# A change to a kernel

A Trainium2 kernel in raw Bass. Each change is traced through the code before it is run; then its result is given, and at the end why.

## The inputs

From the reference program:

~~~python
kernel_name = 'mk_gnn_resnorm_d1_gnn_r64_a62aba'
_drawn_inputs = setup_inputs
def setup_inputs(seed: int=0):
    np.random.seed(seed)
    _w = jnp.asarray
    def _rec_inputs():
        import jax
        import jax.numpy as jnp
        _gk = jax.random.key(seed)
        x = -0.0003713 + 1 * jax.random.normal(jax.random.fold_in(_gk, 1), (100000, 128), jnp.float32)
        src = jax.random.randint(jax.random.fold_in(_gk, 2), (50000,), 0, 100000, jnp.int32)
        dst = jnp.minimum((100000 * jax.random.uniform(jax.random.fold_in(_gk, 3), (50000,)) ** 2.0).astype(jnp.int32), 99999)
        _o = jnp.argsort(dst, stable=True)
        src = src[_o]
        dst = dst[_o]
        edge_attr_64 = 0.000155561 + 1.00019 * jax.random.normal(jax.random.fold_in(_gk, 11), (50000, 64), jnp.float32)
        return (x, src, dst, edge_attr_64)
    x, src, dst, edge_attr_64 = _rec_inputs()
    def _L0_gnn_setup():
        import jax, jax.numpy as jnp
        import numpy as np
        N, E, D, ED = (100000, 9375, 128, 64)
        RMS_EPS = 1.1920929e-07
        DEG_POWER = 0.5
        key = jax.random.key(seed)
        ks = jax.random.split(key, 12)
        s = 0.05
        return {'x': jax.random.normal(ks[0], (N, D), jnp.float32), 'edge_index': jax.random.randint(ks[1], (2, E), 0, N, jnp.int32), 'edge_attr': jax.random.normal(ks[2], (E, ED), jnp.float32), 'W1n': jax.random.normal(ks[3], (D, D), jnp.float32) * s, 'b1n': jnp.zeros((D,), jnp.float32), 'W2n': jax.random.normal(ks[4], (D, D), jnp.float32) * s, 'b2n': jnp.zeros((D,), jnp.float32), 'W1e': jax.random.normal(ks[5], (ED, D), jnp.float32) * s, 'b1e': jnp.zeros((D,), jnp.float32), 'W2e': jax.random.normal(ks[6], (D, D), jnp.float32) * s, 'b2e': jnp.zeros((D,), jnp.float32), 'gin_eps': jnp.float32(0.0), 'rms_w': jnp.ones((D,), jnp.float32)}
    _L0_gnn_all = _L0_gnn_setup()
    _L0_gnn_in = {k: v for k, v in _L0_gnn_all.items() if k in ('W1n', 'b1n', 'W2n', 'b2n', 'W1e', 'b1e', 'W2e', 'b2e', 'gin_eps', 'rms_w')}
    del _L0_gnn_all
    return {'x': x, 'src': src, 'dst': dst, 'edge_attr_64': edge_attr_64, 'L0_gnn_W1n': _L0_gnn_in['W1n'], 'L0_gnn_b1n': _L0_gnn_in['b1n'], 'L0_gnn_W2n': _L0_gnn_in['W2n'], 'L0_gnn_b2n': _L0_gnn_in['b2n'], 'L0_gnn_W1e': _L0_gnn_in['W1e'], 'L0_gnn_b1e': _L0_gnn_in['b1e'], 'L0_gnn_W2e': _L0_gnn_in['W2e'], 'L0_gnn_b2e': _L0_gnn_in['b2e'], 'L0_gnn_gin_eps': _L0_gnn_in['gin_eps'], 'L0_gnn_rms_w': _L0_gnn_in['rms_w']}
def setup_inputs(seed=0):
    import zlib
    import numpy as np
    out = dict(_drawn_inputs(seed))
    spreads = {'L0_gnn_b1n': (0.0, 0.413),
     'L0_gnn_b2n': (0.0, 0.1),
     'L0_gnn_b1e': (0.0, 2.0),
     'L0_gnn_b2e': (0.0, 2.0),
     'L0_gnn_rms_w': (1.0, 0.2)}
    factors = {'edge_attr_64': 6.833, 'L0_gnn_W1e': 6.826, 'L0_gnn_W2e': 5.415}
    for name, (base, spread) in spreads.items():
        noise = np.random.default_rng([zlib.crc32(name.encode()), seed]).standard_normal(out[name].shape)
        drawn = base * np.exp(spread * noise) if base else spread * noise
        out[name] = jnp.asarray(drawn.astype(out[name].dtype))
    for name, factor in factors.items():
        out[name] = (out[name] * factor).astype(out[name].dtype)
    return out
~~~

## The kernel

This version passes the check below. Parts that the changes do not touch are left out, as marked.

~~~python
import concourse.bass as bass
from concourse import mybir
from contextlib import ExitStack
class Count:
    def __init__(self, i, per, base):
        self.i, self.per, self.base = i, per, base
    def __add__(self, k):
        return Count(self.i, self.per, self.base + k)
    def __sub__(self, k):
        return Count(self.i, self.per, self.base - k)
    def __mul__(self, k):
        return Count(self.i, self.per * k, self.base * k)
# ... lines 13 to 17 left out
def build(nc, x, src, dst, edge_attr, W1n, b1n, W2n, b2n, W1e, b1e, W2e, b2e, gin_eps, rms_w, out):
    f32 = mybir.dt.float32
    bf16 = mybir.dt.bfloat16
    f16 = mybir.dt.float16
    i32 = mybir.dt.int32
    ALU = mybir.AluOpType
    ACT = mybir.ActivationFunctionType
    P = 128
    N, D = x.shape
    E, ED = edge_attr.shape
    RMS_EPS = 1.1920929e-07
    LN_EPS = 1e-05
    TB = 4
    W = TB * P
    TILES = -(-E // P)
    BATCHES = -(-TILES // TB)
    BATCHES += BATCHES % 2
    FULL = E // P
    REST = E - FULL * P
# ... lines 37 to 43 stand in the diff
    HIGH += HIGH % 2
    HCH = -(-HIGH // P)
    DIGIT = 2048
    assert E < 65504
    NPP = N // P
    NREM = N - NPP * P
    BN = 16
    SPB = BN // TB
    BLOCKS = -(-(NPP + 1) // BN)
    LASTC = NPP - (BLOCKS - 1) * BN
# ... lines 54 to 56 left out
    agg_d = nc.dram_tensor("agg_scratch", (N, D), f32)
    high_d = nc.dram_tensor("src_high_scratch", (CH * P * P,), f16)
    seg_d = nc.dram_tensor("segment_number_scratch", (CH * P * P,), bf16)
    agg_rows = agg_d[:, :]
    with ExitStack() as ctx:
        def sb(name, shape, dt=f32):
            return ctx.enter_context(nc.sbuf_tensor(name, shape, dt))
        def sem(name):
            return ctx.enter_context(nc.semaphore(name))
        def sems(name, n):
            return [sem(f"{name}{i}") for i in range(n)]
        ident = sb("ident", [P, P])
        iota_i = sb("iota_i", [P, HIGH], i32)
        iota_h = sb("iota_h", [P, HIGH], f16)
        gidx_i = sb("gidx_i", [P, CH, P], i32)
        gidx = sb("gidx", [P, CH, P])
        high_i = sb("high_i", [P, HCH], i32)
        high_no = sb("high_no", [P, HCH])
        ones = sb("ones", [P, P])
        ones_b = sb("ones_b", [P, P], bf16)
        xn = sb("xn", [P, XR, BN, D])
        on = sb("on", [P, 2, BN, D])
        w1e = sb("w1e", [ED, D])
        w2e = sb("w2e", [D, D])
        w1n = sb("w1n", [D, D])
        w2n = sb("w2n", [D, D])
        b1e_c = sb("b1e_c", [D, 1])
        b1n_c = sb("b1n_c", [D, 1])
        rms_b = sb("rms_b", [P, D])
        eps1 = sb("eps1", [P, 1])
# ... lines 87 to 98 stand in the diff
        seg_b = sb("seg_b", [P, CH, P], bf16)
        listing = early.enter_context(ExitStack())
        def sb(name, shape, dt=f32):
            return listing.enter_context(nc.sbuf_tensor(name, shape, dt))
        src_r = sb("src_r", [P, CH, P], i32)
        dst_r = sb("dst_r", [P, CH, P], i32)
        nxt_r = sb("nxt_r", [P, CH, P], i32)
        prv_r = sb("prv_r", [P, CH, P], i32)
        hi_r = sb("hi_r", [P, CH, P], i32)
        lo_r = sb("lo_r", [P, CH, P], i32)
        src_hi_r = sb("src_hi_r", [P, CH, P], i32)
        src_lo_r = sb("src_lo_r", [P, CH, P], i32)
        rows = [sb(f"rows{k}", [P, CH, P]) for k in range(COLS)]
        dst_f = sb("dst_f", [P, CH, P])
        nxt_f = sb("nxt_f", [P, CH, P])
        prv_f = sb("prv_f", [P, CH, P])
        new_f = sb("new_f", [P, CH, P])
        fst_f = sb("fst_f", [P, CH, P])
        open_row = sb("open_row", [1, CH * P + 1])
        open_in = sb("open_in", [1, CH * P])
        open_col = sb("open_col", [P, CH])
        listing.close()
# ... lines 121 to 126 stand in the diff
        sums_t = sb("sums_t", [P, HCH, P])
# ... lines 128 to 143 stand in the diff
        same = sb("same", [P, 2, TB, P])
        carry = sb("carry", [P, 2, TB, P])
        sums = sb("sums", [P, 2, D])
        scaled = sb("scaled", [P, 2, TB, D])
        early.close()
        def sb(name, shape, dt=f32):
            return persistent.enter_context(nc.sbuf_tensor(name, shape, dt))
        ag = sb("ag", [P, AR, BN, D])
        comb = sb("comb", [P, 2, TB, D])
        cT = sb("cT", [P, 2, W])
        hn = sb("hn", [P, 2, W])
        res = sb("res", [P, 2, TB, D])
        rw = sb("rw", [P, 4, TB, D])
        yn = sb("yn", [P, 2, TB, D])
        squares = sb("squares", [P, 4, TB - 1, D])
        last_squares = sb("last_squares", [P, 4, D])
# ... lines 160 to 164 left out
        dev = sb("dev", [P, 4, TB, D])
# ... lines 166 to 168 left out
        ps = [ctx.enter_context(nc.psum_tensor(f"bank{i}", [P, 512], f32)) for i in range(8)]
        zero_set = sem("zero_set")
        consts = sem("consts")
        ident_s = sem("ident_s")
        pads_set = sem("pads_set")
# ... lines 174 to 179 stand in the diff
        pchain = sem("pchain")
        lasts_ready = sem("lasts_ready")
# ... lines 182 to 194 stand in the diff
        cnt_ready = sem("cnt_ready")
        cnt_turned = sem("cnt_turned")
        digits_ready = sem("digits_ready")
        high_out = sem("high_out")
        ea_in = sems("ea_in", 2)
        segq_in = sems("segq_in", 2)
        xs_in = sems("xs_in", XS)
        highq_in = sems("highq_in", 2)
        picks_ready = sem("picks_ready")
        counts_picked = sem("counts_picked")
# ... lines 205 to 207 left out
        ds_ready = sem("ds_ready")
# ... lines 209 to 220 left out
        scaled_ready = sem("scaled_ready")
# ... lines 222 to 251 left out
        def at(n):
            return n.value() if isinstance(n, Count) else n
        def need(eng, s, value):
            if not (isinstance(value, int) and value <= 0):
                eng.wait_ge(s, at(value))
        def apart(eng, passed):
            eng.sem_inc(passed, 1)
# ... lines 259 to 273 left out
        ZERO_COLS = 2 * BN
        ZERO_DMAS = -(-NPP // ZERO_COLS) + 1
        ROW_DMAS = 14
        WEIGHTS = 8
        def index_rows(eng, tile, a, off):
            lo = 1 if off < 0 else 0
            n = 0
            if off < 0:
                eng.dma_start(tile[0:1, 0, 1:P], a[0:P - 1].rearrange("(o c) -> o c", o=1)).then_inc(rows_in, 16)
                eng.dma_start(tile[1:P, 0, :], a[P + off:P * P + off].rearrange("(p c) -> p c", c=P)).then_inc(rows_in, 16)
                n += 2
            span = P * P * (CH - 1)
            eng.dma_start(tile[:, lo:CH - 1, :],
                          a[lo * P * P + off:span + off].rearrange("(k p c) -> p k c", p=P, c=P)).then_inc(rows_in, 16)
            more = FULL - P * (CH - 1)
            eng.dma_start(tile[0:more, CH - 1, :],
                          a[span + off:FULL * P + off].rearrange("(p c) -> p c", c=P)).then_inc(rows_in, 16)
            eng.dma_start(tile[more:more + 1, CH - 1, 0:REST - off],
                          a[FULL * P + off:E].rearrange("(o c) -> o c", o=1)).then_inc(rows_in, 16)
            return n + 3
        x_main = x[0:NPP * P, :].rearrange("(p i) d -> p i d", p=P)
        ag_main = agg_d[0:NPP * P, :].rearrange("(p i) d -> p i d", p=P)
        out_main = out[0:NPP * P, :].rearrange("(p i) d -> p i d", p=P)
        @block.sync
        def _(sp):
            sp.wait_ge(pads_set, 4)
            for tile, a, off in ((dst_r, dst, 0), (nxt_r, dst, 1)):
                index_rows(sp, tile, a, off)
            for o, i in ((w1e[:, :], W1e), (w2e[:, :], W2e), (w1n[:, :], W1n), (w2n[:, :], W2n),
                         (b1e_c[:, :], b1e.rearrange("(p o) -> p o", o=1)),
                         (b1n_c[:, :], b1n.rearrange("(p o) -> p o", o=1)),
# ... lines 305 to 312 stand in the diff
            def high_load(b, s):
                need(sp, picks_ready, b - 1)
                apart(sp, sp_passed)
                sp.dma_start(highq[:, s, :],
                             high_d[bass.ds(at(b * W), W)].rearrange("(o c) -> o c", o=1).partition_broadcast(P)
                             ).then_inc(highq_in[s], 16)
            def edge_loads(b, u):
                s = u % 2
                need(sp, eaT_done, b - 1)
                apart(sp, sp_passed)
                if isinstance(b, int) and b * W + W > E:
                    whole = FULL - b * TB
                    sp.dma_start(ea[:, s, 0:whole, :],
                                 edge_attr[b * W:FULL * P, :].rearrange("(j p) d -> p j d", p=P)).then_inc(ea_in[s], 16)
                    sp.dma_start(ea[0:REST, s, whole, :], edge_attr[FULL * P:E, :]).then_inc(ea_in[s], 16)
                else:
                    sp.dma_start(ea[:, s, :, :],
                                 edge_attr[bass.ds(at(b * W), W), :].rearrange("(j p) d -> p j d", p=P)).then_inc(ea_in[s], 16)
                need(sp, masks_ready, b - 1)
                apart(sp, sp_passed)
                sp.dma_start(segq[:, s, :],
                             seg_d[bass.ds(at(b * W), W)].rearrange("(o c) -> o c", o=1).partition_broadcast(P)
# ... lines 335 to 339 left out
            run(sp, BATCHES, 2, edge_loads, peel=2)
            def load_block(tile, slot, whole, view, B, landed):
                if isinstance(B, int) and B == BLOCKS - 1:
                    sp.dma_start(tile[:, slot, 0:LASTC, :], view[:, B * BN:NPP, :]).then_inc(landed, 16)
                    sp.dma_start(tile[0:NREM, slot, LASTC, :], whole[NPP * P:N, :]).then_inc(landed, 16)
                else:
                    sp.dma_start(tile[:, slot, :, :], view[:, bass.ds(at(B * BN), BN), :]).then_inc(landed, 16)
            for B in range(XR):
                load_block(xn, B, x, x_main, B, xn_in[B])
            for s in range(2):
                sp.wait_ge(scattered[s], 16 * TB * (BATCHES // 2))
            def node_block(B, u):
                if live(B, BLOCKS):
                    need(sp, comb_ready, (B - AR + 1) * SPB)
                    load_block(ag, u % AR, agg_d, ag_main, B, ag_in[u % AR])
                    if not isinstance(B, int) or B >= XR:
                        sp.wait_ge(y_ready, at((B - XR + 1) * SPB))
                        load_block(xn, u % XR, x, x_main, B, xn_in[u % XR])
                C, o = B - XR, (u - XR) % 2
                if live(C, BLOCKS):
                    need(sp, fin_ready, (C + 1) * SPB)
                    if isinstance(C, int) and C == BLOCKS - 1:
                        sp.dma_start(out_main[:, C * BN:NPP, :], on[:, o, 0:LASTC, :]).then_inc(out_sent[o], 16)
                        sp.dma_start(out[NPP * P:N, :], on[0:NREM, o, LASTC, :]).then_inc(out_sent[o], 16)
                    else:
                        sp.dma_start(out_main[:, bass.ds(at(C * BN), BN), :], on[:, o, :, :]).then_inc(out_sent[o], 16)
            run(sp, BLOCKS, XR, node_block, tail=XR)
            for o in range(2):
                blocks = len(range(o, BLOCKS, 2))
                sp.wait_ge(out_sent[o], 16 * (blocks + int((BLOCKS - 1) % 2 == o)))
        @block.gpsimd
# ... lines 371 to 377 stand in the diff
                               pattern=[[-1, P]], channel_multiplier=1).then_inc(ident_s, 1)
            pool.iota(iota_i[:, :], pattern=[[1, HIGH]], base=0, channel_multiplier=0).then_inc(consts, 1)
            pool.iota(gidx_i[:, :, :], pattern=[[P * P, CH], [1, P]], base=0, channel_multiplier=P).then_inc(consts, 1)
            pool.iota(high_i[:, :], pattern=[[P, HCH]], base=0, channel_multiplier=1).then_inc(consts, 1)
            pool.memset(ones[:, :], 1.0).then_inc(consts, 1)
# ... lines 383 to 388 stand in the diff
                apart(pool, pool_passed)
                for j in range(TB):
                    pool.indirect_dma_start(out=xs[:, u, j, :], out_offset=None, in_=x,
                                            in_offset=bass.IndirectOffsetOnAxis(ap=gat_i[:, u, j:j + 1], axis=0)
                                            ).then_inc(xs_in[u], 16)
            def scatter(b, u):
                s = u % 2
                if isinstance(b, int) and b == 0:
                    pool.wait_ge(agg_zeroed, ZERO_DMAS * 16)
                pool.wait_ge(sidx_ready, at(b + 1))
                for j in range(TB):
                    pool.wait_ge(scaled_ready, at(b * TB + j + 1))
                    apart(pool, pool_passed)
                    pool.indirect_dma_start(out=agg_rows,
                                            out_offset=bass.IndirectOffsetOnAxis(ap=sca_i[:, u, j:j + 1], axis=0),
                                            in_=scaled[:, s, j, :], in_offset=None,
                                            bounds_check=N - 1, oob_is_err=False).then_inc(scattered[s], 16)
            def gather_scatter(b, u):
                scatter(b, u)
                if live(b + XS, BATCHES):
                    gather(b + XS, u)
            for b in range(XS):
                gather(b, b)
            run(pool, BATCHES, XS, gather_scatter, peel=1)
            def node_step(n, u):
                m, s = n - 5, (u - 5) % 4
                if live(m, STEPS):
                    pool.wait_ge(res_ready, at(m + 1))
                    need(pool, y_ready, m - 3)
                    pool.tensor_tensor(rw[:, s, :, :], res[:, s % 2, :, :],
                                       rms_b[:, :].unsqueeze(1).to_broadcast([P, TB, D]), ALU.mult).then_inc(rw_ready, 1)
                m, s = n - 8, (u - 8) % 4
                if live(m, STEPS):
                    pool.wait_ge(mean_ready, at(m + 1))
                    need(pool, fin_ready, m - 3)
                    pool.tensor_tensor(dev[:, s, :, :], yn[:, s % 2, :, :],
                                       neg_mean[:, s % 2, :].unsqueeze(2).to_broadcast([P, TB, D]),
                                       ALU.add).then_inc(dev_ready, 1)
                m, s = n - 11, (u - 11) % 4
                if live(m, STEPS):
# ... lines 429 to 433 left out
                    pool.tensor_tensor(on[:, o, h:h + TB, :], dev[:, s, :, :],
                                       vrt[:, s % 2, :].unsqueeze(2).to_broadcast([P, TB, D]),
                                       ALU.mult).then_inc(fin_ready, 1)
            run(pool, STEPS, SPB * XR, node_step, tail=11)
        @block.scalar
        def _(act):
            for k, b2 in ((0, b2e), (1, b2n)):
                act.dma_start(bias_f[:, k, :], b2.rearrange("(o d) -> o d", o=1).partition_broadcast(P)
                              ).then_inc(bias_in, 16)
            act.wait_ge(pads_set, 4)
# ... lines 444 to 461 stand in the diff
                s = u % 2
                need(act, counted, b - 1)
                for j in range(TB):
                    act.activation(steps[:, s, j, :], iota_h[:, 0:P], ACT.Sign,
                                   bias=cols[STEP][:, bass.ds(at(b * TB + j), 1)]).then_inc(steps_ready, 1)
            run(act, BATCHES, 2, count_step)
            def tile_out(b, u, j):
                s = u % 2
                t = b * TB + j
# ... lines 471 to 479 stand in the diff
                    act.wait_ge(eaT_done, at(b + 1))
                    need(act, h_done, b - 1)
                    act.activation(eaT[:, s, :], ps[2][0:ED, :], ACT.Copy).then_inc(eaT_ready, 1)
                if live(b - 1, BATCHES):
                    tile_out(b - 1, u - 1, 0)
                if live(b, BATCHES):
                    act.wait_ge(deg_ready, at(b + 1))
                    need(act, masks_ready, b - 1)
                    act.activation(ds[:, s, :], deg[:, s, :], ACT.Sqrt).then_inc(ds_ready, 1)
                    act.wait_ge(h_done, at(b + 1))
                    need(act, m_done, b - 1)
                    act.activation(he[:, s, :], ps[3][:, :], ACT.Relu, bias=b1e_c[:, 0:1]).then_inc(h_ready, 1)
                if live(b - 1, BATCHES):
                    for j in range(1, TB):
                        tile_out(b - 1, u - 1, j)
            run(act, BATCHES, 2, edge_step, tail=1, peel=1)
            def node_step(n, u):
                m, s = n - 7, (u - 7) % 2
                if live(m, STEPS):
                    act.wait_ge(rin_ready, at(m + 1))
                    need(act, y_ready, m - 1)
                    act.activation(rrt[:, s, :], rin[:, s, :], ACT.Sqrt).then_inc(rrt_ready, 1)
                m, s = n - 2, (u - 2) % 2
                if live(m, STEPS):
                    act.wait_ge(cT_done, at(m + 1))
                    need(act, hn_done, m - 1)
                    act.activation(cT[:, s, :], ps[s][:, :], ACT.Copy).then_inc(cT_ready, 1)
                m, s = n - 3, (u - 3) % 2
                if live(m, STEPS):
                    act.wait_ge(hn_done, at(m + 1))
                    need(act, o_done, m - 1)
                    act.activation(hn[:, s, :], ps[2 + s][:, :], ACT.Relu, bias=b1n_c[:, 0:1]).then_inc(hn_ready, 1)
                m, s = n - 11, (u - 11) % 2
                if live(m, STEPS):
                    act.wait_ge(vin_ready, at(m + 1))
                    need(act, fin_ready, m - 1)
                    act.activation(vrt[:, s, :], vin[:, s, :], ACT.Sqrt).then_inc(vrt_ready, 1)
# ... lines 517 to 532 left out
            run(act, STEPS, SPB * XR, node_step, tail=11)
        @block.vector
        def _(dve):
            done = [0]
            def link(ins):
# ... lines 538 to 574 stand in the diff
            link(dve.scalar_tensor_tensor(fst_f[:, :, :], gidx[:, :, :], 1.0, new_f[:, :, :], ALU.add, ALU.mult))
            for k in range(CH):
                dve.tensor_tensor_scan(rows[SEG][:, k, :], ones[:, :], new_f[:, k, :], 0.0, ALU.mult, ALU.add)
                last = dve.tensor_tensor_scan(prv_f[:, k, :], ones[:, :], fst_f[:, k, :], 0.0, ALU.mult, ALU.max)
            link(last)
            last = dve.tensor_copy(seg_b[:, :, :], rows[SEG][:, :, :])
            dve.tensor_copy(open_col[:, :], prv_f[:, :, P - 1]).then_inc(lasts_ready, 1)
# ... lines 582 to 603 stand in the diff
                s = u % 2
                need(dve, counted, b - 1)
                for j in range(TB):
                    dve.tensor_scalar(oh_hi[:, s, j, :], iota_h[:, :], cols[HI][:, bass.ds(at(b * TB + j), 1)], None,
                                      ALU.is_equal).then_inc(high_hot, 1)
            run(dve, BATCHES, 2, count_step)
# ... lines 610 to 615 stand in the diff
            link(dve.tensor_copy(sums_flat[:, 512:HCH * P], ps[5][:, 0:HCH * P - 512]))
            dve.tensor_tensor(cnt2[:, :, 0], sums_t[:, :, 0], sums_t[:, :, P - 1], ALU.add)
            link(dve.tensor_tensor(cnt2[:, :, 1:P], sums_t[:, :, 1:P], sums_t[:, :, 0:P - 1], ALU.subtract))
            link(dve.tensor_scalar(cnt_i[:, :], cnt2[:, :, :].rearrange("p c l -> p (c l)"), 0.5, None, ALU.mult))
# ... lines 620 to 634 stand in the diff
                                                    ps[s][:, j * P:(j + 1) * P], ALU.is_equal, ALU.mult,
                                                    accum_out=deg[:, s, j:j + 1])
                last.then_inc(deg_picked, 1)
                dve.wait_ge(deg_picked, at(b + 1))
                dve.tensor_scalar(deg[:, s, :], deg[:, s, :], 1.0, None, ALU.max).then_inc(deg_floored, 1)
                dve.wait_ge(deg_floored, at(b + 1))
                dve.reciprocal(deg[:, s, :], deg[:, s, :]).then_inc(deg_ready, 1)
            def edge_step(b, u):
                s = u % 2
                need(dve, scattered[s], (b // 2 - XS // 2 + 1) * 16 * TB)
                dve.tensor_copy(sca_i[:, u, :], cols[SCAT][:, bass.ds(at(b * TB), TB)]).then_inc(sidx_ready, 1)
                dve.wait_ge(segq_in[s], at((b // 2 + 1) * 16))
                need(dve, tile_summed, (b - 1) * TB)
                dve.tensor_scalar(carry[:, s, :, :].rearrange("p j c -> p (j c)"), segq[:, s, :], 0.0,
                                  ident[:, P - 1:P], ALU.is_equal, ALU.mult)
                dve.wait_ge(ds_ready, at(b + 1))
                for j in range(TB):
                    last = dve.tensor_scalar(same[:, s, j, :], segq[:, s, j * P:(j + 1) * P],
                                             cols[SEG][:, bass.ds(at(b * TB + j), 1)], ds[:, s, j:j + 1],
                                             ALU.is_equal, ALU.mult)
                last.then_inc(masks_ready, 1)
                if live(b + 2, BATCHES):
                    pick_columns(b + 2, s)
                dve.wait_ge(xs_in[u], at((b // XS + 1) * 16 * TB))
                dve.wait_ge(m_done, at(b + 1))
                dve.tensor_tensor(msg[:, s, :, :].rearrange("p j d -> p (j d)"), ps[4 + s][:, :],
                                  xs[:, u, :, :].rearrange("p j d -> p (j d)"), ALU.add).then_inc(msg_ready, 1)
                if live(b + XS, BATCHES):
                    dve.tensor_copy(gat_i[:, u, :], cols[SRC][:, bass.ds(at((b + XS) * TB), TB)]
# ... lines 664 to 673 stand in the diff
                    dve.wait_ge(res_ready, at(m + 1))
                    need(dve, rin_sum, m - 1)
                    dve.scalar_tensor_tensor(last_squares[:, s, :], res[:, s, TB - 1, :], 1.0, res[:, s, TB - 1, :],
                                             ALU.mult, ALU.mult, accum_out=ssq[:, s, TB - 1:TB]).then_inc(ssq_last, 1)
                m, s, r = n - 10, (u - 10) % 2, (u - 10) % 4
                if live(m, STEPS):
                    dve.wait_ge(dev_ready, at(m + 1))
                    need(dve, vin_sum, m - 1)
                    dve.scalar_tensor_tensor(last_squares[:, 2 + s, :], dev[:, r, TB - 1, :], 1.0, dev[:, r, TB - 1, :],
                                             ALU.mult, ALU.mult, accum_out=var_sum[:, s, TB - 1:TB]
                                             ).then_inc(var_last, 1)
                m, s = n - 7, (u - 7) % 4
                if live(m, STEPS):
# ... lines 687 to 690 left out
                    for j in range(TB):
                        last = dve.scalar_tensor_tensor(yn[:, s % 2, j, :], rw[:, s, j, :], rrt[:, s % 2, j:j + 1],
                                                        xn[:, xsl, h + j, :], ALU.mult, ALU.add,
# ... lines 694 to 696 left out
                if live(m, STEPS):
# ... lines 698 to 700 left out
                    dve.tensor_scalar(rin[:, s, :], ssq[:, s, :], 1.0 / D, RMS_EPS, ALU.mult, ALU.add
                                      ).then_inc(rin_sum, 1)
                m, s = n - 10, (u - 10) % 2
                if live(m, STEPS):
# ... lines 705 to 707 left out
                    dve.tensor_scalar(vin[:, s, :], var_sum[:, s, :], 1.0 / D, LN_EPS, ALU.mult, ALU.add
                                      ).then_inc(vin_sum, 1)
                s = u % 2
                if live(n, STEPS):
# ... lines 712 to 715 left out
                    dve.scalar_tensor_tensor(comb[:, s, :, :], xn[:, xsl, h:h + TB, :], eps1[:, 0:1],
                                             ag[:, asl, h:h + TB, :], ALU.mult, ALU.add).then_inc(comb_ready, 1)
                m, s = n - 6, (u - 6) % 2
                if live(m, STEPS):
                    dve.wait_ge(rin_sum, at(m + 1))
                    dve.reciprocal(rin[:, s, :], rin[:, s, :]).then_inc(rin_ready, 1)
                m, s = n - 10, (u - 10) % 2
                if live(m, STEPS):
                    dve.wait_ge(vin_sum, at(m + 1))
                    dve.reciprocal(vin[:, s, :], vin[:, s, :]).then_inc(vin_ready, 1)
                m, s = n - 7, (u - 7) % 2
                if live(m, STEPS):
                    dve.wait_ge(y_ready, at(m + 1))
                    need(dve, dev_ready, m - 1)
                    dve.tensor_scalar(neg_mean[:, s, :], ysum[:, s, :], -1.0 / D, None,
                                      ALU.mult).then_inc(mean_ready, 1)
                m, s = n - 4, (u - 4) % 2
                if live(m, STEPS):
# ... lines 734 to 737 left out
                    need(dve, rw_ready, m - 1)
                    dve.tensor_tensor(res[:, s, :, :].rearrange("p j d -> p (j d)"), ps[4 + s][:, :],
                                      xn[:, xsl, h:h + TB, :].rearrange("p j d -> p (j d)"),
                                      ALU.add).then_inc(res_ready, 1)
# ... lines 742 to 764 stand in the diff
                    pe.wait_ge(high_hot, at(b * TB + j + 1))
                    pe.wait_ge(steps_ready, at(b * TB + j + 1))
                    first = isinstance(b, int) and b == 0 and j == 0
                    end = isinstance(b, int) and b == BATCHES - 1 and j == TB - 1
                    pe.matmul(ps[0][:, :], steps[:, s, j, :], oh_hi[:, s, j, 0:512], start=first, stop=end)
                    last = pe.matmul(ps[1][:, 0:HIGH - 512], steps[:, s, j, :], oh_hi[:, s, j, 512:HIGH],
# ... lines 771 to 773 left out
            pe.wait_ge(cnt_ready, 1)
            pe.wait_ge(cols_ready, COLS)
            for c in range(HCH):
                last = pe.transpose(ps[4 + c // 4][:, (c % 4) * P:(c % 4 + 1) * P], cnt[:, c * P:(c + 1) * P],
# ... lines 778 to 783 stand in the diff
                    pe.wait_ge(picks_ready, at(b + 1))
                    need(pe, deg_picked, b - 1)
                for c in range(HCH):
                    for d in range(2):
                        last = pe.matmul(ps[s][:, j * P:(j + 1) * P], picks[:, s, c, j * P:(j + 1) * P],
                                         digits[:, d, c * P:(c + 1) * P], start=c + d == 0,
                                         stop=c == HCH - 1 and d == 1)
                if j == TB - 1:
                    last.then_inc(counts_picked, 1)
            def tile_sum(b, u, j):
# ... lines 794 to 798 left out
                need(pe, scaled_ready, t - 1)
                first = isinstance(t, int) and t == 0
                last = pe.matmul(ps[6 + j % 2][:, 0:D], same[:, s, j, :], msg[:, s, j, :], start=True, stop=first)
                if not first:
                    pe.wait_ge(sums_ready, at(t))
                    last = pe.matmul(ps[6 + j % 2][:, 0:D], carry[:, s, j, :], sums[:, (j - 1) % 2, :],
                                     start=False, stop=True)
                last.then_inc(tile_summed, 1)
            def edge_step(b, u):
                s = u % 2
                if live(b, BATCHES):
                    loads = (b // 2 + 1) * 16 + (16 if isinstance(b, int) and b * W + W > E else 0)
# ... lines 811 to 813 left out
                    for j in range(TB):
                        last = pe.transpose(ps[2][0:ED, j * P:(j + 1) * P], ea[:, s, j, :], ident[:, :])
# ... lines 816 to 820 left out
                if live(b, BATCHES):
                    pe.wait_ge(eaT_ready, at(b + 1))
                    need(pe, h_ready, b)
                    pe.matmul(ps[3][:, :], w1e[:, :], eaT[:, s, :], start=True, stop=True).then_inc(h_done, 1)
# ... lines 825 to 828 left out
                if live(b, BATCHES):
                    need(pe, msg_ready, b - 1)
                    pe.matmul(ps[4 + s][:, :], ones_b[:, :], bias[:, 0, :, :].rearrange("p j d -> p (j d)"),
# ... lines 832 to 848 left out
            def node_step(n, u):
# ... lines 850 to 867 left out
                if live(m, STEPS):
                    pe.wait_ge(cT_ready, at(m + 1))
                    need(pe, hn_ready, m - 1)
                    pe.matmul(ps[2 + s][:, :], w1n[:, :], cT[:, s, :], start=True, stop=True).then_inc(hn_done, 1)
# ... lines 872 to 890 left out
~~~

## The check

Each version is built for the chip and then run in the instruction-level simulator with its race detector on. The run must end, and the outputs must be finite and agree with the reference within bounds. A version can fail by a data race, a semaphore race, a deadlock, NaN or inf, wrong values, a read of memory that it has not written, or a refusal by the build. The simulator fills memory that was never written with NaN and refuses most reads of bytes that still belong to an earlier tile. The race detector takes semaphore waits and drains, with what follows from them, as order. Queue order serves between TensorE's matmuls and transposes, except in the row-tile case below; on another engine it does not order a compute instruction's write after an earlier compute instruction's read, whatever the distance. It also counts as data races, when nothing orders them, two engines on one PSUM bank and 32-partition quadrant, reads included; two matmuls from different row tiles of one tiling mode into one bank and quadrant; and two Pool instructions in which different Q7 cores both read or both write the same 16 partitions, the cores being counted from each operand's start partition. A wait on an engine's compute instruction covers its earlier compute instructions. Most reads of SBUF or PSUM bytes last written under another tensor's name are refused, padding included.

## Change 1, to the kernel above

~~~diff
--- before.py
+++ after.py
@@ -37,7 +37,7 @@
     CH = TB
     assert BATCHES * TB <= CH * P and FULL // P == CH - 1
     NO_NODE = 2 * N
-    XS = 18
+    XS = 24
     assert XS % 2 == 0
     SKIP = 1000000.0
     HIGH = -(-N // P)
@@ -87,12 +87,13 @@
         bias_f = sb("bias_f", [P, 2, D])
         bias_r = sb("bias_r", [P, 2, D])
         bias_s = sb("bias_s", [P, 2, D])
+        bias_m = sb("bias_m", [P, 2, D])
         bias_p = sb("bias_p", [P, 2, D], bf16)
         bias = sb("bias", [P, 2, TB, D], bf16)
         persistent, early = ctx, ctx.enter_context(ExitStack())
         def sb(name, shape, dt=f32):
             return early.enter_context(nc.sbuf_tensor(name, shape, dt))
-        HI, STEP, SRC, SCAT, SEG, RDEG, SRC_LO = range(7)
+        HI, STEP, SRC, SRC_LO, SCAT, SEG, LEN = range(7)
         COLS = 7
         cols = [sb(f"cols{k}", [P, CH * P]) for k in range(COLS)]
         high_b = sb("high_b", [P, CH, P], f16)
@@ -121,6 +122,18 @@
         def sb(name, shape, dt=f32):
             return early.enter_context(nc.sbuf_tensor(name, shape, dt))
         xs = sb("xs", [P, XS, TB, D])
+        digits = sb("digits", [P, 2, HCH * P], f16)
+        gat_i = sb("gat_i", [P, XS, TB], i32)
+        sca_i = sb("sca_i", [P, XS, TB], i32)
+        ea = sb("ea", [P, 2, TB, ED])
+        segq = sb("segq", [P, 2, W], bf16)
+        highq = sb("highq", [P, 2, W], f16)
+        picks = sb("picks", [P, 2, HCH, W], f16)
+        deg = sb("deg", [P, 2, 2 * TB])
+        ds = sb("ds", [P, 2, 2 * TB])
+        counting = early.enter_context(ExitStack())
+        def sb(name, shape, dt=f32):
+            return counting.enter_context(nc.sbuf_tensor(name, shape, dt))
         oh_hi = sb("oh_hi", [P, 2, TB, HIGH], f16)
         steps = sb("steps", [P, 2, TB, P], f16)
         cnt = sb("cnt", [P, HCH * P])
@@ -128,16 +141,10 @@
         cnt2 = sb("cnt2", [P, HCH, P])
         cnt_i = sb("cnt_i", [P, HCH * P], i32)
         digit_i = sb("digit_i", [P, 2, HCH * P], i32)
-        digits = sb("digits", [P, 2, HCH * P], f16)
-        gat_i = sb("gat_i", [P, XS, TB], i32)
-        sca_i = sb("sca_i", [P, XS, TB], i32)
-        ea = sb("ea", [P, 2, TB, ED])
-        segq = sb("segq", [P, 2, W], bf16)
-        highq = sb("highq", [P, 2, W], f16)
-        picks = sb("picks", [P, 2, HCH, W], f16)
+        counting.close()
+        def sb(name, shape, dt=f32):
+            return early.enter_context(nc.sbuf_tensor(name, shape, dt))
         picked = sb("picked", [P, 2, TB, P])
-        deg = sb("deg", [P, 2, TB])
-        ds = sb("ds", [P, 2, TB])
         eaT = sb("eaT", [ED, 2, W])
         he = sb("he", [P, 2, W])
         msg = sb("msg", [P, 2, TB, D])
@@ -174,6 +181,7 @@
         rows_in = sem("rows_in")
         wts_in = sem("wts_in")
         bias_in = sem("bias_in")
+        bias_ready = sem("bias_ready")
         agg_zeroed = sem("agg_zeroed")
         dchain = sem("dchain")
         achain = sem("achain")
@@ -182,13 +190,18 @@
         lasts_turned = sem("lasts_turned")
         open_scanned = sem("open_scanned")
         open_turned = sem("open_turned")
-        len_ready = sem("len_ready")
-        rdeg_ready = sem("rdeg_ready")
+        lists_ready = sem("lists_ready")
+        dst_parts_ready = sem("dst_parts_ready")
+        src_parts_ready = sem("src_parts_ready")
+        src_ready = sem("src_ready")
+        high_ready = sem("high_ready")
         rows_ready = sem("rows_ready")
         cols_turned = sem("cols_turned")
         cols_ready = sem("cols_ready")
         seg_out = sem("seg_out")
         iota_set = sem("iota_set")
+        eps_ready = sem("eps_ready")
+        gidx_set = sem("gidx_set")
         high_hot = sem("high_hot")
         steps_ready = sem("steps_ready")
         counted = sem("counted")
@@ -305,8 +318,17 @@
                          (rms_b[:, :], rms_w.rearrange("(o d) -> o d", o=1).partition_broadcast(P)),
                          (eps1[:, :], gin_eps.rearrange("(o d) -> o d", o=1).partition_broadcast(P))):
                 sp.dma_start(o, i).then_inc(wts_in, 16)
+            sp.wait_ge(rows_in, 16 * ROW_DMAS)
+            sp.wait_ge(wts_in, 16 * WEIGHTS)
+            sp.wait_ge(zero_set, 1)
+            for c in range(0, NPP, ZERO_COLS):
+                w = min(ZERO_COLS, NPP - c)
+                sp.dma_start(ag_main[:, c:c + w, :],
+                              on.rearrange("p o i d -> p (o i) d")[:, 0:w, :]).then_inc(agg_zeroed, 16)
+            sp.dma_start(agg_d[NPP * P:N, :], on[0:NREM, 0, 0, :]).then_inc(agg_zeroed, 16)
             sp.wait_ge(rows_ready, 1)
             sp.dma_start(seg_d[:].rearrange("(k p c) -> p k c", p=P, c=P), seg_b[:, :, :]).then_inc(seg_out, 16)
+            sp.wait_ge(high_ready, 1)
             sp.dma_start(high_d[:].rearrange("(k p c) -> p k c", p=P, c=P), high_b[:, :, :]).then_inc(high_out, 16)
             sp.wait_ge(seg_out, 16)
             sp.wait_ge(high_out, 16)
@@ -371,7 +393,6 @@
         def _(pool):
             for t, v in ((dst_r, NO_NODE), (nxt_r, NO_NODE), (prv_r, NO_NODE), (src_r, 0)):
                 pool.memset(t[:, :, :], v).then_inc(pads_set, 1)
-            pool.memset(on[:, :, :, :], 0.0).then_inc(zero_set, 1)
             pool.memset(ident[:, :], 0.0).then_inc(pchain, 1)
             pool.wait_ge(pchain, 1)
             pool.affine_select(out=ident[:, :], in_=ident[:, :], compare_op=ALU.not_equal, fill=1.0, base=0,
@@ -383,6 +404,25 @@
             pool.memset(ones_b[:, :], 1.0).then_inc(consts, 1)
             pool.memset(cnt[:, :], 0.0).then_inc(consts, 1)
             pool.memset(ea[:, :, :, :], 0.0).then_inc(consts, 1)
+            pool.memset(on[:, :, :, :], 0.0).then_inc(zero_set, 1)
+            links = [1]
+            def link(ins):
+                links[0] += 1
+                ins.then_inc(pchain, 1)
+                pool.wait_ge(pchain, links[0])
+            pool.wait_ge(bias_in, 32)
+            pool.wait_ge(ident_s, 1)
+            link(pool.memset(bias_s[:, :, :], 0.0))
+            for k in range(3):
+                link(pool.tensor_copy(bias_p[:, :, :], bias_f[:, :, :]))
+                link(pool.tensor_copy(bias_r[:, :, :], bias_p[:, :, :]))
+                pool.tensor_tensor(bias_f[:, :, :], bias_f[:, :, :], bias_r[:, :, :], ALU.subtract)
+                link(pool.tensor_tensor(bias_m[:, :, :], bias_r[:, :, :],
+                                        ident[:, k:k + 1].unsqueeze(1).to_broadcast([P, 2, D]), ALU.mult))
+                link(pool.tensor_tensor(bias_s[:, :, :], bias_s[:, :, :], bias_m[:, :, :], ALU.add))
+            for j in range(TB):
+                last = pool.tensor_copy(bias[:, :, j, :], bias_s[:, :, :])
+            last.then_inc(bias_ready, 1)
             def gather(b, u):
                 pool.wait_ge(gidx_ready, at(b + 1))
                 need(pool, msg_ready, b - XS + 1)
@@ -444,18 +484,19 @@
             for tile, a, off in ((prv_r, dst, -1), (src_r, src, 0)):
                 index_rows(act, tile, a, off)
             act.wait_ge(rows_in, 16 * ROW_DMAS)
-            act.wait_ge(wts_in, 16 * WEIGHTS)
-            act.wait_ge(zero_set, 1)
-            for c in range(0, NPP, ZERO_COLS):
-                w = min(ZERO_COLS, NPP - c)
-                act.dma_start(ag_main[:, c:c + w, :],
-                              on.rearrange("p o i d -> p (o i) d")[:, 0:w, :]).then_inc(agg_zeroed, 16)
-            act.dma_start(agg_d[NPP * P:N, :], on[0:NREM, 0, 0, :]).then_inc(agg_zeroed, 16)
-            act.wait_ge(len_ready, 1)
-            act.activation(rows[RDEG][:, :, :], rows[RDEG][:, :, :], ACT.Sqrt).then_inc(rdeg_ready, 1)
-            for k in range(COLS):
+            for f, r in ((dst_f, dst_r), (prv_f, prv_r), (nxt_f, nxt_r)):
+                act.activation(f[:, :, :], r[:, :, :], ACT.Copy).then_inc(lists_ready, 1)
+            act.activation(rows[SRC][:, :, :], src_r[:, :, :], ACT.Copy).then_inc(src_ready, 1)
+            def column(k):
                 act.wait_ge(cols_turned, k + 1)
                 act.activation(cols[k][:, :], ps[4 + k % 2][:, :], ACT.Copy).then_inc(cols_ready, 1)
+            column(HI)
+            column(STEP)
+            act.wait_ge(src_parts_ready, 1)
+            act.activation(rows[SRC_LO][:, :, :], src_lo_r[:, :, :], ACT.Copy).then_inc(src_ready, 1)
+            act.activation(high_b[:, :, :], src_hi_r[:, :, :], ACT.Copy).then_inc(high_ready, 1)
+            for k in range(SRC, COLS):
+                column(k)
             act.wait_ge(cols_ready, COLS)
             act.wait_ge(iota_set, 1)
             def count_step(b, u):
@@ -471,9 +512,10 @@
                 act.wait_ge(tile_summed, at(t + 1))
                 act.activation(sums[:, j % 2, :], ps[6 + j % 2][:, 0:D], ACT.Copy).then_inc(sums_ready, 1)
                 if j == 0:
+                    act.wait_ge(ds_ready, at(b + 1))
                     need(act, scattered[s], b // 2 * 16 * TB)
                 act.activation(scaled[:, s, j, :], ps[6 + j % 2][:, 0:D], ACT.Copy,
-                               scale=cols[RDEG][:, bass.ds(at(t), 1)]).then_inc(scaled_ready, 1)
+                               scale=ds[:, s, TB + j:TB + j + 1]).then_inc(scaled_ready, 1)
             def edge_step(b, u):
                 s = u % 2
                 if live(b, BATCHES):
@@ -538,37 +580,19 @@
                 done[0] += 1
                 ins.then_inc(dchain, 1)
                 dve.wait_ge(dchain, done[0])
-            dve.wait_ge(bias_in, 32)
-            dve.wait_ge(ident_s, 1)
-            for k in range(3):
-                link(dve.tensor_copy(bias_p[:, :, :], bias_f[:, :, :]))
-                link(dve.tensor_copy(bias_r[:, :, :], bias_p[:, :, :]))
-                if k == 0:
-                    link(dve.tensor_scalar(bias_s[:, :, :], bias_r[:, :, :], ident[:, k:k + 1], None, ALU.mult))
-                else:
-                    link(dve.scalar_tensor_tensor(bias_s[:, :, :], bias_r[:, :, :], ident[:, k:k + 1],
-                                                  bias_s[:, :, :], ALU.mult, ALU.add))
-                link(dve.tensor_tensor(bias_f[:, :, :], bias_f[:, :, :], bias_r[:, :, :], ALU.subtract))
-            for j in range(TB):
-                last = dve.tensor_copy(bias[:, :, j, :], bias_s[:, :, :])
-            link(last)
             dve.wait_ge(consts, 7)
             dve.tensor_copy(iota_h[:, :], iota_i[:, :]).then_inc(iota_set, 1)
             dve.tensor_copy(high_no[:, :], high_i[:, :])
-            link(dve.tensor_copy(gidx[:, :, :], gidx_i[:, :, :]))
+            dve.tensor_copy(gidx[:, :, :], gidx_i[:, :, :]).then_inc(gidx_set, 1)
+            dve.wait_ge(gidx_set, 1)
             dve.wait_ge(rows_in, 16 * ROW_DMAS)
-            dve.tensor_copy(dst_f[:, :, :], dst_r[:, :, :])
-            dve.tensor_copy(nxt_f[:, :, :], nxt_r[:, :, :])
             dve.tensor_scalar(hi_r[:, :, :], dst_r[:, :, :], 7, None, ALU.arith_shift_right)
-            dve.tensor_scalar(lo_r[:, :, :], dst_r[:, :, :], P - 1, None, ALU.bitwise_and)
+            link(dve.tensor_scalar(lo_r[:, :, :], dst_r[:, :, :], P - 1, None, ALU.bitwise_and))
+            dve.tensor_copy(rows[HI][:, :, :], hi_r[:, :, :])
+            dve.tensor_scalar(rows[STEP][:, :, :], lo_r[:, :, :], -1.0, 0.5, ALU.mult, ALU.add).then_inc(dst_parts_ready, 1)
             dve.tensor_scalar(src_hi_r[:, :, :], src_r[:, :, :], 7, None, ALU.arith_shift_right)
-            dve.tensor_scalar(src_lo_r[:, :, :], src_r[:, :, :], P - 1, None, ALU.bitwise_and)
-            dve.tensor_copy(rows[SRC][:, :, :], src_r[:, :, :])
-            link(dve.tensor_copy(prv_f[:, :, :], prv_r[:, :, :]))
-            dve.tensor_copy(rows[HI][:, :, :], hi_r[:, :, :])
-            dve.tensor_scalar(rows[STEP][:, :, :], lo_r[:, :, :], -1.0, 0.5, ALU.mult, ALU.add)
-            dve.tensor_copy(rows[SRC_LO][:, :, :], src_lo_r[:, :, :])
-            dve.tensor_copy(high_b[:, :, :], src_hi_r[:, :, :])
+            dve.tensor_scalar(src_lo_r[:, :, :], src_r[:, :, :], P - 1, None, ALU.bitwise_and).then_inc(src_parts_ready, 1)
+            dve.wait_ge(lists_ready, 3)
             dve.tensor_tensor(nxt_f[:, :, :], dst_f[:, :, :], nxt_f[:, :, :], ALU.is_equal)
             link(dve.tensor_tensor(new_f[:, :, :], dst_f[:, :, :], prv_f[:, :, :], ALU.not_equal))
             dve.scalar_tensor_tensor(rows[SCAT][:, :, :], nxt_f[:, :, :], SKIP, dst_f[:, :, :], ALU.mult, ALU.add)
@@ -582,22 +606,20 @@
             link(last)
             dve.memset(open_row[:, 0:1], 0.0)
             dve.wait_ge(lasts_turned, 1)
-            link(dve.tensor_copy(open_in[:, :], ps[4][0:1, :]))
+            link(dve.tensor_copy(open_in[:, :], ps[6][0:1, :]))
             link(dve.tensor_tensor_scan(open_row[:, 1:CH * P + 1], open_in[:, :], open_in[:, :], 0.0,
                                         ALU.max, ALU.max))
             dve.sem_inc(open_scanned, 1)
             dve.wait_ge(open_turned, 1)
-            link(dve.tensor_copy(open_col[:, :], ps[5][:, 0:CH]))
+            link(dve.tensor_copy(open_col[:, :], ps[7][:, 0:CH]))
             for k in range(CH):
                 last = dve.tensor_scalar(fst_f[:, k, :], prv_f[:, k, :], open_col[:, k:k + 1], None, ALU.max)
             link(last)
             link(dve.scalar_tensor_tensor(new_f[:, :, :], fst_f[:, :, :], -1.0, gidx[:, :, :], ALU.mult, ALU.add))
-            link(dve.tensor_scalar(new_f[:, :, :], new_f[:, :, :], 2.0, None, ALU.add))
-            dve.reciprocal(rows[RDEG][:, :, :], new_f[:, :, :]).then_inc(len_ready, 1)
-            dve.sem_inc(rows_ready, 1)
+            dve.tensor_scalar(rows[LEN][:, :, :], new_f[:, :, :], 2.0, None, ALU.add).then_inc(rows_ready, 1)
             dve.wait_ge(wts_in, 16 * WEIGHTS)
-            link(dve.tensor_scalar(eps1[:, :], eps1[:, :], 1.0, None, ALU.add))
-            dve.wait_ge(cols_ready, COLS)
+            dve.tensor_scalar(eps1[:, :], eps1[:, :], 1.0, None, ALU.add).then_inc(eps_ready, 1)
+            dve.wait_ge(cols_ready, SRC + 1)
             dve.tensor_copy(gat_i[:, :, :].rearrange("p b j -> p (b j)"), cols[SRC][:, 0:XS * TB]
                             ).then_inc(gidx_ready, XS)
             def count_step(b, u):
@@ -610,6 +632,14 @@
             dve.wait_ge(counted, BATCHES)
             dve.tensor_copy(cnt[:, 0:512], ps[0][:, :])
             dve.tensor_copy(cnt[:, 512:HIGH], ps[1][:, 0:HIGH - 512]).then_inc(cnt_ready, 1)
+            def pick_columns(b, s):
+                dve.wait_ge(highq_in[s], at((b // 2 + 1) * 16))
+                need(dve, counts_picked, b - 1)
+                for c in range(HCH):
+                    last = dve.tensor_scalar(picks[:, s, c, :], highq[:, s, :], high_no[:, c:c + 1], None, ALU.is_equal)
+                last.then_inc(picks_ready, 1)
+            for b in range(2):
+                pick_columns(b, b)
             dve.wait_ge(cnt_turned, 1)
             sums_flat = sums_t[:, :, :].rearrange("p c l -> p (c l)")
             dve.tensor_copy(sums_flat[:, 0:512], ps[4][:, :])
@@ -620,15 +650,10 @@
             dve.tensor_scalar(digit_i[:, 0, :], cnt_i[:, :], DIGIT - 1, None, ALU.bitwise_and)
             link(dve.tensor_scalar(digit_i[:, 1, :], cnt_i[:, :], 65536 - DIGIT, None, ALU.bitwise_and))
             dve.tensor_copy(digits[:, :, :], digit_i[:, :, :]).then_inc(digits_ready, 1)
-            def pick_columns(b, s):
-                dve.wait_ge(highq_in[s], at((b // 2 + 1) * 16))
-                need(dve, counts_picked, b - 1)
-                for c in range(HCH):
-                    last = dve.tensor_scalar(picks[:, s, c, :], highq[:, s, :], high_no[:, c:c + 1], None, ALU.is_equal)
-                last.then_inc(picks_ready, 1)
             def degrees(b, s):
                 dve.wait_ge(counts_picked, at(b + 1))
                 need(dve, ds_ready, b - 1)
+                dve.tensor_copy(deg[:, s, TB:2 * TB], cols[LEN][:, bass.ds(at(b * TB), TB)])
                 for j in range(TB):
                     last = dve.scalar_tensor_tensor(picked[:, s, j, :], iota_h[:, 0:P],
                                                     cols[SRC_LO][:, bass.ds(at(b * TB + j), 1)],
@@ -664,10 +689,10 @@
                                     ).then_inc(gidx_ready, 1)
                 if live(b + 1, BATCHES):
                     degrees(b + 1, 1 - s)
-            for b in range(2):
-                pick_columns(b, b)
+            dve.wait_ge(cols_ready, COLS)
             degrees(0, 0)
             run(dve, BATCHES, XS, edge_step, peel=1)
+            dve.wait_ge(eps_ready, 1)
             def node_step(n, u):
                 m, s = n - 6, (u - 6) % 2
                 if live(m, STEPS):
@@ -742,23 +767,30 @@
             run(dve, STEPS, SPB * XR, node_step, tail=10)
         @block.tensor
         def _(pe):
-            pe.wait_ge(ident_s, 1)
-            pe.wait_ge(consts, 7)
-            pe.wait_ge(lasts_ready, 1)
-            for k in range(CH):
-                last = pe.transpose(ps[4][0:1, k * P:(k + 1) * P], open_col[:, k:k + 1], ident[:, :])
-            last.then_inc(lasts_turned, 1)
-            pe.wait_ge(open_scanned, 1)
-            for k in range(CH):
-                last = pe.transpose(ps[5][:, k:k + 1], open_row[0:1, k * P:(k + 1) * P], ident[0:1, 0:1])
-            last.then_inc(open_turned, 1)
-            pe.wait_ge(rows_ready, 1)
-            pe.wait_ge(rdeg_ready, 1)
-            for k in range(COLS):
+            def turn(k):
                 need(pe, cols_ready, k - 1)
                 for c in range(CH):
                     last = pe.transpose(ps[4 + k % 2][:, c * P:(c + 1) * P], rows[k][:, c, :], ident[:, :])
                 last.then_inc(cols_turned, 1)
+            pe.wait_ge(ident_s, 1)
+            pe.wait_ge(consts, 7)
+            pe.wait_ge(dst_parts_ready, 1)
+            turn(HI)
+            turn(STEP)
+            pe.wait_ge(lasts_ready, 1)
+            for k in range(CH):
+                last = pe.transpose(ps[6][0:1, k * P:(k + 1) * P], open_col[:, k:k + 1], ident[:, :])
+            last.then_inc(lasts_turned, 1)
+            pe.wait_ge(src_ready, 2)
+            turn(SRC)
+            turn(SRC_LO)
+            pe.wait_ge(open_scanned, 1)
+            for k in range(CH):
+                last = pe.transpose(ps[7][:, k:k + 1], open_row[0:1, k * P:(k + 1) * P], ident[0:1, 0:1])
+            last.then_inc(open_turned, 1)
+            pe.wait_ge(rows_ready, 1)
+            for k in range(SCAT, COLS):
+                turn(k)
             def count_step(b, u):
                 s = u % 2
                 for j in range(TB):
@@ -778,6 +810,7 @@
                                     ident[:, :])
             last.then_inc(cnt_turned, 1)
             pe.wait_ge(wts_in, 16 * WEIGHTS)
+            pe.wait_ge(bias_ready, 1)
             pe.wait_ge(digits_ready, 1)
             def pick_counts(b, s, j):
                 if j == 0:
~~~

### Trace

1. Hunks in order.
- `XS` 18 to 24: sizes `xs`, `gat_i`, `sca_i`.
- New `bias_m`; columns renumbered `HI, STEP, SRC, SRC_LO, SCAT, SEG, LEN = 0..6`.
- `digits`, `gat_i`, `sca_i`, `ea`, `segq`, `highq`, `picks`, `deg`, `ds` move before a new stack `counting`. Once it closes, `picked` through `scaled` lie over its bytes. `deg` and `ds` widen to 2*TB.
- New semaphores: `bias_ready`, `lists_ready`, `dst_parts_ready`, `src_parts_ready`, `src_ready`, `high_ready`, `eps_ready`, `gidx_set`.
- SP takes the zeroing DMAs of `agg_d`; Pool takes the bias split.
- ACT takes the list conversions, and its columns are interleaved. `scaled` is scaled from `ds[:, s, TB + j]`.
- DVE drops the reciprocal of lengths into `rows[RDEG]`, waits `cols_ready` at `SRC + 1` before `gat_i`, and picks earlier.
- PE turns columns in stages. The open rows use banks 6 and 7, and PE waits on `bias_ready`.

2. Sizes. BATCHES: TILES = 391, so 98 batches. `xs` grows from 18*2048 = 36864 to 24*2048 = 49152 bytes, which is +12288, and `bias_m` adds 1024. `counting` holds `oh_hi` 12512, `steps` 2048, `cnt`, `sums_t`, `cnt2` and `cnt_i` at 3584 each, and `digit_i` 7168: 36064 in all. `picked` through `scaled` is 29696 and now lies inside it. The early peak therefore falls, and space is no concern.

3. Does the `counting` overlay hold?
- `picked`, `eaT` and `he` lie on `oh_hi`. PE's count matmuls come before `counted` and `cnt_turned`, which DVE waits on before `picked`. ACT writes `eaT` after `eaT_done`, a later PE increment.
- `msg` and `same` touch `steps`, `cnt` and `sums_t`. `cnt` is read by the transposes behind `cnt_turned`, and `sums_t` by a linked subtract.
- `carry`, `sums` and `scaled` touch `cnt2`, `cnt_i` and `digit_i`, all read before `digits_ready`, which PE awaits.

These are ordered.

4. Startup for a cycle. DVE sets `dst_parts_ready` after `rows_in`; PE turns HI and STEP; ACT's `column(HI)` and `column(STEP)` follow. ACT then needs `src_parts_ready`, which DVE sets unconditionally, and raises `src_ready` to 2. PE's `lasts_ready` needs `lists_ready` 3, which ACT sets before its columns. `turn(2)` needs `cols_ready` 1, `turn(3)` needs 2, and `turn(4)` needs 3. ROW_DMAS is 3+3+5+3 = 14. SP's `zero_set` comes from Pool before Pool's `bias_in` wait, and ACT issues those DMAs first. No cycle appears.

5. Pool bias split. `bias_p` is linked, then `bias_r` is linked. The subtract is not linked, but the following `bias_m` link covers it because a wait on an engine's compute instruction covers its earlier compute instructions. All operands are SBUF and whole partitions, so each Q7 core stays on its own 16, and the links supply the waits that the check asks for between these Pool instructions. `bias_m` is written before it is read. PE waits `bias_ready`. Closed.

6. Which bytes does `xs` cover? `listing` is closed just before `xs`, so `xs` takes its start. Listing in order: eight int tiles (`src_r` to `src_lo_r`) of 2048 bytes, then `rows0` to `rows6`, then five f tiles and the open rows. One `xs` batch slot is TB*128*4 = 2048 bytes. So slots 0..7 lie on the int tiles, and slots 8..14 on `rows[0..6]`. In particular slot 12 is `rows[SCAT]`, slot 13 is `rows[SEG]` and slot 14 is `rows[LEN]`. The rest of `listing`, about 45 KB, falls inside 49152.

7. What lets gathers start? `pool.wait_ge(gidx_ready, at(b + 1))`; the `msg_ready` need is at most 0 for b < XS. The loop `for b in range(XS): gather(b, b)` writes slots 0..23. `gidx_ready` rises by XS = 24 at once, on the DVE copy that sits behind `dve.wait_ge(cols_ready, SRC + 1)`, that is 3. The old code waited for COLS = 7 there.

8. What does `cols_ready` 3 cover?
- ACT raises it to 3 in `column(SRC)`, after its `rows[SRC_LO]` and `high_b` copies, so the int tiles are done.
- `rows[HI]`, `rows[STEP]` and `rows[SRC]` have been turned by PE.
- `turn(SRC_LO)` precedes the transposes that raise `open_turned`, which DVE awaited, so slot 11 is covered.
- `turn(k)` for SCAT, SEG and LEN runs after `pe.wait_ge(rows_ready, 1)`, and DVE raises `rows_ready` just before the `gat_i` copy.

Between that rise and the copy DVE waits only on `wts_in` and `cols_ready` 3, neither of which waits for those three turns.

9. Does another wait on Pool's path cover them? Before the gathers Pool waits `pchain`, `bias_in`, `ident_s` and `gidx_ready`. None depends on `cols_turned` 5..7. The later `dve.wait_ge(cols_ready, COLS)` stands before `degrees(0, 0)`, long after the `gidx_ready` increment. So the indirect DMA of gather 12 writes `xs[:, 12, 0..3, :]` over `rows[SCAT]` while PE's `pe.transpose(..., rows[k][:, c, :], ident)` for k = 4 may still read it. Gathers 13 and 14 do the same to `rows[SEG]` and `rows[LEN]`. Pool issuing twelve gathers first takes time, but it is no order.

10. Could the values show it first? Twelve earlier gathers of four DMAs each would likely let PE finish, so the bytes may well be right. The detector counts waits, and there are none here. A late transpose would meet bytes of another tensor, but only on a less likely schedule.

11. `ds` reuse. ACT writes `ds[:, s, :]` for batch b behind `masks_ready`, which covers DVE's reads. ACT itself now also reads `ds` as a scale in `tile_out(b-2, 3)`. Before the write it passes `tile_out(b-1, 0)`, whose tile sum t = 4(b-1) needs `scaled_ready` t-1. That covers only j = 2 of batch b-2. Queue order on ACT does not cover a write after a read, so j = 3 is doubtful; some PE lines are left out, so this stays a secondary suspicion.

12. PSUM: open rows on banks 6 and 7, column turns on 4 and 5. DVE reads 6 behind `lasts_turned` and 7 behind `open_turned`, and no other engine uses those banks then. Closed.

13. Weighing: no hang, space fault or illegal operand was found. The first fault is the early release of gathers at `cols_ready` 3 against PE reads of `rows[SCAT]`, `rows[SEG]` and `rows[LEN]`. It is unordered on every schedule. The `ds` reuse would be of the same kind, later. The forecast is a data race.

Verdict before the run: it fails with a data race (chance of passing: 5 in 100).

### Result

The version failed with a data race.

~~~text
RaceCondition: Single-core race (core 0)
WRITE(xs) without proper synchronization with prior op READ(rows4) which is PE instruction #25, but this WRITE is only synchronized with PE instructions through #24. The current op is SDMA packets on SWDGE queue 0 (qPoolDynamic) engines 0,1,2,3,4,5,6,7,8,9,10,11,12,13,14,15 (#48 on engine 0).
Prior Instruction I-9990 :  PE Matmult wait:S[cols_ready]>=3 out=[dt.float32@bank4_set:[[512, 128], [1, 128]]] in=[dt.float32@ident_set:[[128, 128], [1, 128]], dt.float32@rows4_set:[[512, 128], [1, 128]]] start_tensor_calc=True stop_tensor_calc=True is_transpose=True tile_size=(128, 128) tile_position=(0, 0) 
Current Instruction I-556 :  PL DMACopy out=[dt.float32@xs_set+6144:[[12288, 128], [1, 128]]] in=[dt.float32@in_x_set:[[128, 100000], [1, 128]], dt.int32@gat_i_set+48:[[96, 128], [1, 1]], R[Pool_last_index_554]] queue=qPoolDynamic mode=Copy oob_is_err=True cce_op=AluOpType.bypass single_packet=False ant_dge_precooked=False  update:S[xs_in12]+=16
  Fil
~~~

## Trying a fix

Steps 6 to 9 found this: `xs+6144` is slot 12, over `rows4`, `rows[SCAT]`; PE #25 follows `cols_ready>=3`. The message is cut after `Fil`. Gathers from slot 12 need Pool to wait for `COLS`; earlier ones stay early. Step 11's `ds` reuse needs `scaled_ready`.

~~~diff
--- before.py
+++ after.py
@@ -449,4 +449,6 @@
                     gather(b + XS, u)
             for b in range(XS):
+                if b == 8 + SCAT:
+                    pool.wait_ge(cols_ready, COLS)
                 gather(b, b)
             run(pool, BATCHES, XS, gather_scatter, peel=1)
@@ -528,4 +530,5 @@
                     act.wait_ge(deg_ready, at(b + 1))
                     need(act, masks_ready, b - 1)
+                    need(act, scaled_ready, (b - 1) * TB)
                     act.activation(ds[:, s, :], deg[:, s, :], ACT.Sqrt).then_inc(ds_ready, 1)
                     act.wait_ge(h_done, at(b + 1))
~~~

`cols_ready` 7 follows every PE column turn, so slots 12 to 14 and later ones are free; startup up to it waits on no gather. ACT's wait for 4(b - 1) counts only tiles already issued, the last being j = 3 of batch b - 2, so it cannot block and closes the `ds` reuse. No bytes are added. The remaining risk is a hidden fault where later tiles lie over shifted early ones, since some lines are left out. Chance of passing: 79 in 100.

The patched version passed the check.

The run confirms that with both hunks the check reports no fault; it tests neither hunk alone, and the patched version was not run on a chip. The Pool wait cures the race. It gives up the overlap of gathers 12 to 23 with the last column turns, though only slots 12 to 14 need it. "Step 11's `ds` reuse needs `scaled_ready`" guesses at left-out PE lines; no run reported that reuse.

## Why change 1 failed

The rule is the check's: waits give order. Before the change DVE's wait for `cols_ready` at `COLS` protected these lines. The Trainium skill's page "Trainium Architecture — The Big Picture" calls unsynchronised access to the same memory a real hazard, so a chip could go wrong too: a gather landing before the transpose corrupts scatter indices. Twelve earlier gathers may make that unlikely (not run).

The trace in hindsight. The verdict's forecast of a data race was right. Steps 6 to 9 decided it, naming `rows[SCAT]`, slot 12 and DVE's wait for `cols_ready` 3; the `cols_ready` 3 in the message is another wait, PE's own in `turn(SCAT)`. Step 6's "The rest of `listing`, about 45 KB" is false: 15 tiles take 30720 bytes and the rest is 14356 before padding; the total, 45076, is what is near 45 KB. Step 10's guess that PE would likely finish first stays open. Step 11's second suspicion, which it left open on left-out lines, was not reported; the patched version adds `need(act, scaled_ready, (b - 1) * TB)`, which covers j = 3 of batch b-2. Whether the check would refuse a version without that wait is not run.

To carry over. When a change lowers a wait count that releases writes into reused SBUF bytes, list every read and write of the old tiles and check that the lower count, or another wait on that path, still covers each one.
